# A change to a kernel

A Trainium2 kernel in raw Bass. Each change is traced through the code before it is run; then its result is given, and at the end why.

## The inputs

From the reference program:

~~~python
kernel_name = 'mk_gnn_ffn_d2_gnn_r32_1ab6b6'
~~~

The reference program's inputs, by name, type and shape:

~~~text
x: float32 [625, 768]
src: int32 [10000]
dst: int32 [10000]
L0_gnn_W1s: float32 [768, 768]
L0_gnn_b1s: float32 [768]
L0_gnn_W1d: float32 [768, 768]
L0_gnn_b1d: float32 [768]
L0_gnn_attn1: float32 [8, 96]
L0_gnn_ln1_w: float32 [768]
L0_gnn_ln1_b: float32 [768]
L0_gnn_Wos: float32 [768, 768]
L0_gnn_bos: float32 [768]
L0_gnn_Wod: float32 [768, 768]
L0_gnn_bod: float32 [768]
L0_gnn_attno: float32 [1, 768]
L0_gnn_lno_w: float32 [768]
L0_gnn_lno_b: float32 [768]
L0_ffn_wq: float32 [512, 768]
L0_ffn_bq: float32 [512]
L0_ffn_bn_gamma: float32 [512]
L0_ffn_bn_beta: float32 [512]
L0_ffn_bn_mean: float32 [512]
L0_ffn_bn_var: float32 [512]
L0_ffn_keys: float32 [4, 800, 128]
L0_ffn_w_down_tab: float32 [800, 1]
L0_ffn_w_up_tab: float32 [800, 1]
L0_ffn_a_w1: float32 [44, 16]
L0_ffn_a_w2: float32 [16, 44]
L0_ffn_a_w3: float32 [44, 16]
L0_ffn_s_w1: float32 [1024, 768]
L0_ffn_s_w2: float32 [768, 1024]
L0_ffn_s_w3: float32 [1024, 768]
L1_gnn_W1: float32 [768, 768]
L1_gnn_att_src1: float32 [768]
L1_gnn_att_dst1: float32 [768]
L1_gnn_b1: float32 [768]
L1_gnn_W2: float32 [768, 768]
L1_gnn_att_src2: float32 [768]
L1_gnn_att_dst2: float32 [768]
L1_gnn_b2: float32 [768]
L1_ffn_Wg: float32 [768, 4]
L1_ffn_bg: float32 [4]
L1_ffn_Wge: float32 [4, 768, 8]
L1_ffn_bge: float32 [4, 8]
L1_ffn_W1: float32 [32, 768, 96]
L1_ffn_b1: float32 [32, 96]
L1_ffn_W2: float32 [32, 96, 768]
L1_ffn_b2: float32 [32, 768]
~~~

## The kernel

This version passes the check below. Parts that the changes do not touch are left out, as marked.

~~~python
from contextlib import ExitStack
import numpy as np
import concourse.bass as bass
from concourse import mybir
F32 = mybir.dt.float32
BF16 = mybir.dt.bfloat16
FP16 = mybir.dt.float16
U32 = mybir.dt.uint32
ALU = mybir.AluOpType
ACT = mybir.ActivationFunctionType
AX = mybir.AxisListType.X
N, E, D = 625, 10000, 768
P = 125
TT = N // P
ET = E // P
KC = D // 128
HALF = D // 2
RING = 5
EG = ET // RING
BODY = 2 * RING
LAG = 11
HEADS = 8
TROWS = 128 * 3052
FILLW = 1526
KNN, PH, NKEY = 16, 4, 800
HK = PH * KNN
HIDA = 44
HIDS = 1024
EXP, MH = 32, 96
XH = EXP * MH
XC = XH // 128
NEG = -1.0e30
EPS = 1e-5
NPS = 3
def emit(nc, a, out):
    ctx = ExitStack()
    with ctx:
        arena = ctx.enter_context(nc.sbuf_tensor("arena", [128, 52900], F32))
        DB = [ctx.enter_context(nc.psum_tensor(f"DB{i}", [128, 1024], F32)) for i in range(4)]
        ACC = DB[3]
        def sem(name):
            return ctx.enter_context(nc.semaphore(name))
        def at(off, n, p=128):
            return arena[0:p, off:off + n]
        def at3(off, x, y, p=128):
            return arena[0:p, off:off + x * y].rearrange("p (x y) -> p x y", x=x)
        XRES = at3(0, TT, D, P)
        XN = at3(3840, TT, D, P)
        XT = at3(7680, KC, N)
        CNT = at3(11520, TT, N, P)
        NODE = at3(14720, TT, D, P)
        HACC = at3(18560, TT, D, P)
        WA = at3(22400, KC, D)
        WB = at3(27008, KC, D)
        BS, BD, LNW, LNB = (at(31616 + D * i, D, P) for i in range(4))
        PT = [at3(34688 + N * i, TT, P, P) for i in range(2)]
        LGS = at3(35938, EG + 1, RING * HEADS, P)
        TB = [at(36640 + 5000 * i, 5000, P) for i in range(2)]
        U = at3(36640, RING, D, P)
        V = at3(36640 + RING * D, RING, D, P)
        ZT = [at3(44320 + 750 * i, KC, P) for i in range(2)]
        OHS = [arena[0:P, 46640 + 313 * i:46640 + 313 * (i + 1)].bitcast(BF16)[:, 0:N] for i in range(2)]
        OHD = [arena[0:P, 47266 + 313 * i:47266 + 313 * (i + 1)].bitcast(BF16)[:, 0:N] for i in range(2)]
        IOTA = arena[0:P, 34688:34688 + 313].bitcast(FP16)[:, 0:N]
        IOTF = at(18560, N, P)
        CXS = arena[0:P, 36640:36640 + 4520].bitcast(BF16).rearrange("p (t n) -> p t n", t=ET)
        CXD = arena[0:P, 41160:41160 + 5000].bitcast(BF16).rearrange("p (t n) -> p t n", t=ET)
        MN = at3(46640, 2, D, P)
        FILL = at(48176, FILLW)
        ATR = at(48176, D, P)
        LGD = at(48176 + D, BODY, P)
        ATT = at3(49702, KC, HEADS)
        ATC = at(49750, KC)
        IDX = arena[0:P, 49760:49920].bitcast(U32).rearrange("p (a t) -> p a t", a=2)
        TIDX = arena[0:P, 49920:50000].bitcast(U32)
        IDF = at3(50000, 2, ET, P)
        TIF = at(50160, ET, P)
        ZERO = arena[0:P, 50250:50570].bitcast(BF16)
        WQ = at3(22400, KC, PH * 128)
        SW2 = at3(25472, 8, D)
        KEYS = at3(14720, PH, NKEY)
        SIL = [at(17920, N), at(51083, N)]
        OHB = at3(18560, HK, 32, P)
        V16, XDV, GAT, WDC, WUC = (at3(20608 + 320 * i, TT, HK, P) for i in range(5))
        GS = at3(31616, 8, N)
        SWR = at3(36616, 8, D)
        SC = [at(42760 + NKEY * i, NKEY, P) for i in range(2)]
        WK = at(44360, NKEY, P)
        OHA = at3(45160, HK, 32, P)
        OHAT = [at3(47208 + 1000 * i, 8, P) for i in range(2)]
        ZG = at3(49208, 2, N, 88)
        XDT = at(50458, N, HK)
# ... lines 93 to 95 left out
        TBL = at3(52188, 4, 64)
        QT = at3(3840, PH, N)
        SELP = at(6340, 1024, P)
        IDXK = arena[0:P, 7364:7428].bitcast(U32)
        IDA = arena[0:P, 7428:7492].bitcast(U32)
        IDB = arena[0:P, 7492:7556].bitcast(U32)
        IDKF = at3(7556, 1, HK, P)
        BNV = at3(52826, 5, PH)
        BNA = at(52846, PH)
        BNB = at(52850, PH)
        GB = [at(31616 + D * i, D, P) for i in range(6)]
        ASB = at(36224, N, P)
        EB = [at(36864 + 640 * i, N, P) for i in range(2)]
        PG = [at3(38144 + 640 * i, TT, P, P) for i in range(2)]
        DG = at3(39424, TT, P, P)
        MB = at3(40100, TT, N, P)
        JUNK = at(43300, D, P)
        HS = at3(11520, XC, N)
        W2 = at3(26520, XC, D)
        W1R = at3(44952, 4, D)
        SELE = at(48024, XH, EXP)
        B2 = at(51096, D, EXP)
        GT = [at(3840 + N * i, N) for i in range(2)]
        CT = at(5090, N, EXP)
        RT = at3(5720, TT, 36, P)
        RG = at3(5900, TT, 12, P)
        RE = at3(5960, TT * 4, 14, P)
        RGO = at3(6240, TT, 12, P)
        REO = at3(6300, TT * 4, 14, P)
        TOPG = at3(6580, TT, 8, P)
        TOPE = at3(6620, TT * 4, 8, P)
        REPG = at3(6780, TT, 8, P)
        REPE = at3(6820, TT * 4, 8, P)
        GV = at3(6980, TT, 4, P)
        EV = at3(7000, TT * 4, 8, P)
        GSM = at(7160, TT, P)
        ESM = at(7165, TT * 4, P)
        COMB = at3(7185, TT, EXP, P)
        B1C = at(7345, XC)
        BR = at(7370, 36, P)
        WR = at3(51864, KC, 36)
        IDENT = at(52444, P, P)
        IO32 = at(52570, 32, P)
        STATS = at3(52602, TT * 2, 6, P)
        MV = at3(52662, TT, 2, P)
        RSTD = at(52672, TT, P)
        MX = at3(52810, 2, HEADS, P)
        NMX = at3(52686, 2, HEADS, P)
        DEN = at3(52702, 2, HEADS, P)
        RDEN = at(52718, HEADS, P)
        SX = at(52726, TT, P)
        CMB = at(52731, TT, P)
        AS = at(52736, TT, P)
        AD = at(52741, TT, P)
        KM = at3(52746, TT, PH, P)
        KS = at3(52766, TT, PH, P)
        ONES = at(52786, 2, P)
        VARE = at(52788, TT, P)
        EXPN = at(52794, 6)
        BNR = at(52800, PH)
        MBONES = at(43225 + 843, P, P)
        FS = [nc.dram_tensor(f"src_rows{l}", (N, D), F32, kind="Internal").ap() for l in range(2)]
        FD = [nc.dram_tensor(f"dst_rows{l}", (N, D), F32, kind="Internal").ap() for l in range(2)]
        LT = [nc.dram_tensor(f"logits{l}", (TROWS, h), F32, kind="Internal").ap() for l, h in enumerate((HEADS, 1))]
        pe_done = sem("pe_done")
        copied = [sem(f"copied{i}") for i in range(NPS)]
        acc_free = sem("acc_free")
        dve_step, act_step, pool_step = sem("dve_step"), sem("act_step"), sem("pool_step")
# ... lines 164 to 167 left out
        var_ok, rstd_ok = sem("var_ok"), sem("rstd_ok")
# ... lines 169 to 174 left out
        feat = sem("feat")
# ... lines 176 to 179 left out
        lg_done, lg_copied = sem("lg_done"), sem("lg_copied")
        scattered = sem("scattered")
        tb_in = [sem("tb_in0"), sem("tb_in1")]
        negmax, exped, p_ready, pv_done = (sem(s) for s in ("negmax", "exped", "p_ready", "pv_done"))
# ... lines 184 to 193 left out
        w2_in, xb_in = sem("w2_in"), sem("xb_in")
        sele_ok, rt_ok, rexp, comb_ok = (sem(s) for s in ("sele_ok", "rt_ok", "rexp", "comb_ok"))
        y_out = sem("y_out")
        out_v = out.rearrange("(t p) d -> p t d", p=P)
        G, ngroups = {}, [0]
        def take(name, count):
            G[name] = ngroups[0]
            ngroups[0] += count
        for l in range(2):
# ... lines 203 to 206 left out
            take(f"pt{l}", TT * (HEADS if l == 0 else 1))
# ... lines 208 to 223 left out
        for l in range(2):
# ... lines 225 to 227 left out
            take(f"gt{l}", TT)
# ... lines 229 to 233 left out
        accs = {}
        n = 0
        for name in ("gat0", "gat1", "dense0", "dense1"):
            accs[name] = n
            n += TT
        def buf(g):
            return DB[g % NPS]
        def halves(b):
            return b[0:P, :].rearrange("p (a n) -> p a n", a=2)[:, :, 0:HALF]
        def split(ap):
            return ap.rearrange("p (a n) -> p a n", a=2)
        def tiles(b, p=128):
            return b[0:p, 0:640].rearrange("p (t n) -> p t n", t=TT)[:, :, 0:P]
        def nodes(ap):
            return ap.rearrange("p (t n) -> p t n", t=TT)
        def ready(eng, g):
            eng.wait_ge(pe_done, g + 1)
        def read_out(eng, g):
            eng.wait_ge(copied[g % NPS], g // NPS + 1)
        def all_read_out(eng, name, count):
            for g in range(max(0, count - NPS), count):
                read_out(eng, G[name] + g)
        def claim(pe, g):
            if g >= NPS:
                pe.wait_ge(copied[g % NPS], g // NPS)
        def claim_acc(pe, n):
            if n:
                pe.wait_ge(acc_free, n)
        LH = (HEADS, 1)
        PTB = (0, TT * HEADS)
        def cnt_main(i):
            return DB[1 + i // 2][0:P, 512 * (i % 2):512 * (i % 2) + 512] if i < 4 else DB[3][0:P, 0:512]
        def cnt_rest(i):
            return DB[3][0:P, 512 + 113 * i:512 + 113 * (i + 1)]
        block = ctx.enter_context(nc.Block())
        @block.sync
        def _(sp):
            def rows(w):
                return w.rearrange("(c p) n -> p c n", p=128)
            def bcast(v):
                return v.rearrange("(o n) -> o n", o=1).broadcast_to([P, v.shape[0]])
# ... lines 275 to 290 left out
            for l in range(2):
                for t in range(TT):
                    read_out(sp, G[f"proj{l}"] + 2 * t)
                    read_out(sp, G[f"proj{l}"] + 2 * t + 1)
                    sp.dma_start(FS[l][t * P:(t + 1) * P, :], NODE[:, t, :]).then_inc(rows_out, 16)
                    sp.dma_start(FD[l][t * P:(t + 1) * P, :], HACC[:, t, :]).then_inc(rows_out, 16)
                if l == 0:
                    sp.dma_start(WA, rows(a["Wos"])).then_inc(wa_in, 16)
                    sp.dma_start(WB, rows(a["Wod"])).then_inc(wb_in, 16)
                    sp.wait_ge(filled, 32)
                    sp.dma_start(ATR, bcast(a["attno"])).then_inc(atr_in, 16)
# ... lines 302 to 308 left out
                for i in range(TT):
                    n = TT * l + i
                    if i >= 2:
                        sp.wait_ge(pe_done, G[f"pt{l}"] + LH[l] * (i - 1))
# ... lines 313 to 341 left out
            for i, name in enumerate(("as1", "ad1", "gb1", "as2", "ad2", "gb2")):
                sp.dma_start(GB[i], bcast(a[name])).then_inc(gb_in, 16)
            sp.dma_start(WB, rows(a["G2"])).then_inc(wb_in, 16)
            sp.wait_ge(feat, 6 * TT)
            for m in range(XC):
                if m == 4:
                    sp.dma_start(B2, a["b2"]).then_inc(xb_in, 16)
                    sp.dma_start(WR, a["Wr"].rearrange("p (c n) -> p c n", c=KC)).then_inc(xb_in, 16)
                    all_read_out(sp, "xT5", KC)
                    sp.dma_start(BR, bcast(a["br"])).then_inc(xb_in, 16)
                    sp.dma_start(B1C, a["b1c"]).then_inc(xb_in, 16)
                    for c in range(3):
                        sp.dma_start(W2[:, 8 * c:8 * c + 8, :], rows(a["W2"])[:, 8 * c:8 * c + 8, :]).then_inc(w2_in, 16)
                if m >= 4:
                    sp.wait_ge(pe_done, G["exp"] + 2 * (m - 4) + 1)
# ... lines 357 to 363 left out
        def _(pool):
            steps = [0]
            def link(ins):
                steps[0] += 1
                ins.then_inc(pool_step, 1)
                pool.wait_ge(pool_step, steps[0])
# ... lines 370 to 382 left out
            def rsqrt_var(n):
                pool.wait_ge(var_ok, n + 1)
                pool.tensor_tensor(RSTD, VARE, EXPN[0:P, 0:TT], ALU.pow).then_inc(rstd_ok, 1)
# ... lines 386 to 389 left out
            for l in range(2):
                pool.wait_ge(rows_out, 32 * TT * (l + 1))
                if l == 0:
                    pool.wait_ge(pe_done, G["cx"] + 1)
                def scatter(t):
                    pool.wait_ge(lg_copied, t // RING + 2 if l == 0 else EG + 1 + t // RING + 1)
                    if ET * l + t:
                        pool.wait_ge(scattered, 16 * (ET * l + t))
                    pool.indirect_dma_start(
                        out=LT[l], out_offset=bass.IndirectOffsetOnAxis(ap=TIDX[:, t:t + 1], axis=0),
                        in_=LGS[:, t // RING + 1 - l, LH[l] * (t % RING):LH[l] * (t % RING + 1)], in_offset=None,
                    ).then_inc(scattered, 16)
                for t in range(ET):
                    r = t % RING
                    if t >= LAG:
                        scatter(t - LAG)
# ... lines 406 to 413 left out
                for t in range(ET - LAG, ET):
# ... lines 415 to 423 left out
            rsqrt_var(5)
            pool.wait_ge(feat, 6 * TT)
            link(pool.memset(SELE, 1.0))
            link(pool.affine_select(out=SELE, in_=SELE, compare_op=ALU.is_ge, fill=0.0, base=0,
                                    pattern=[[1, XH]], channel_multiplier=-MH))
            pool.affine_select(out=SELE, in_=SELE, compare_op=ALU.is_ge, fill=0.0, base=MH - 1,
                               pattern=[[-1, XH]], channel_multiplier=MH).then_inc(sele_ok, 1)
        @block.tensor
        def _(pe):
            mm = nc.tensor.matmul
            def turn_nodes(i, src):
                pe.wait_ge(feat, TT * (i + 1))
                for c in range(KC):
                    g = G[f"xT{i}"] + c
                    claim(pe, g)
                    for t in range(TT):
                        last = nc.tensor.transpose(buf(g)[:, 128 * t:128 * t + P], src[:, t, 128 * c:128 * (c + 1)], IDENT)
                    last.then_inc(pe_done, 1)
                all_read_out(pe, f"xT{i}", KC)
            def node_rows(g, t, w):
                claim(pe, g)
                for c in range(KC):
                    for s in range(2):
                        last = mm(buf(g)[0:P, 512 * s:512 * s + HALF], XT[:, c, t * P:(t + 1) * P],
                                  w[:, c, HALF * s:HALF * (s + 1)], start=c == 0, stop=c == KC - 1)
                last.then_inc(pe_done, 1)
            def wide_rows(g, chunks, lhs, rhs, m=128):
                claim(pe, g)
                for c in range(chunks):
                    for lo, hi, at0 in ((0, 4, 0), (4, 5, 512)):
                        o = buf(g)[0:m, at0:at0 + 128 * (hi - lo)].rearrange("p (t n) -> p t n", n=128)[:, :, 0:P]
                        last = mm(o, lhs(c), rhs(c)[:, lo * P:hi * P], start=c == 0, stop=c == chunks - 1)
                last.then_inc(pe_done, 1)
            def turn_tiles(g, src, p=P):
                claim(pe, g)
                for t in range(TT):
                    last = nc.tensor.transpose(buf(g)[0:p, 128 * t:128 * t + P], src(t), IDENT)
                last.then_inc(pe_done, 1)
            counts = [(cnt_main(i), i, 0, 512) for i in range(TT)] + [(cnt_rest(i), i, 512, N) for i in range(4)]
            banks = [DB[1][0:P, 0:512], DB[1][0:P, 512:1024], DB[2][0:P, 0:512], DB[2][0:P, 512:1024],
                     DB[3][0:P, 0:512], DB[3][0:P, 512:1024]]
            pe.wait_ge(consts, 4)
            for l in range(2):
# ... lines 467 to 479 left out
                if l == 0:
# ... lines 481 to 487 left out
                        def count(r, some):
                            for o, i, lo, hi in some:
                                last = mm(o, OHD[r % 2][:, i * P:(i + 1) * P], OHS[r % 2][:, lo:hi], start=False, stop=False)
                            return last
                        def turn(r, half):
                            pe.wait_ge(zt_copied, 2 * BODY * g + 2 * r + half + 2)
                            for c in range(3):
                                f = 128 * (3 * half + c)
                                last = nc.tensor.transpose(zps[:, c, 0:P], U[:, r % RING, f:f + 128], IDENT)
                            last.then_inc(zt_done, 1)
                        def logits(r):
                            pe.wait_ge(zt_copied, 2 * BODY * g + 2 * r + 4)
                            if r % RING == 0:
                                pe.wait_ge(lg_copied, 2 * g + r // RING + 1)
                            for c in range(KC):
                                o = 512 + nh * (r % RING)
                                last = mm(DB[0][0:P, o:o + nh], ZT[r % 2][:, c, :], ATT[:, c, :], start=c == 0, stop=c == KC - 1)
                            last.then_inc(lg_done, 1)
# ... lines 506 to 518 left out
                    pe.wait_ge(cnt_ok, 1)
                    pe.wait_ge(lg_copied, EG + 1)
                H, HD = LH[l], D // LH[l]
                heads = [(i, h) for i in range(TT) for h in range(H)]
                def turn_head(k):
                    i, h = heads[k]
                    pe.wait_ge(p_ready, PTB[l] + k + 1)
                    view = TB[i % 2][:, 0:N * H].rearrange("p (n h) -> p h n", h=H)[:, h, :]
                    turn_tiles(G[f"pt{l}"] + k, lambda t: view[:, t * P:(t + 1) * P])
                turn_head(0)
                for k, (i, h) in enumerate(heads):
                    if k + 1 < len(heads):
                        turn_head(k + 1)
                    read_out(pe, G[f"pt{l}"] + k)
                    if h == 0:
                        claim_acc(pe, accs[f"gat{l}"] + i)
                    pieces = [(512 * (h // 4) + HD * (h % 4), h * HD, HD)] if H > 1 else [(0, 0, HALF), (512, HALF, HALF)]
                    for o, f, w in pieces:
                        for j in range(TT):
                            last = mm(ACC[0:P, o:o + w], PT[k % 2][:, j, :], NODE[:, j, f:f + w], start=j == 0, stop=j == TT - 1)
                    last.then_inc(pv_done, 1)
            turn_nodes(2, XN)
            pe.wait_ge(ffn_in, 16)
# ... lines 542 to 605 left out
            for l in range(2):
# ... lines 607 to 614 left out
                for t in range(TT):
                    last = mm(buf(g)[0:P, 128 * t:128 * t + P], MBONES, DG[:, t, :], start=True, stop=True)
                last.then_inc(pe_done, 1)
                def turn_weights(i):
                    pe.wait_ge(p_ready, PTB[1] + TT + TT * l + i + 1)
                    turn_tiles(G[f"gt{l}"] + i, lambda t: EB[i % 2][:, t * P:(t + 1) * P])
                for i in range(TT):
                    turn_weights(i)
                    read_out(pe, G[f"gt{l}"] + i)
                    claim_acc(pe, accs[f"dense{l}"] + i)
                    for s in range(2):
                        for j in range(TT):
                            last = mm(ACC[0:P, 512 * s:512 * s + HALF], PG[i % 2][:, j, :],
                                      NODE[:, j, HALF * s:HALF * (s + 1)], start=j == 0, stop=j == TT - 1)
                    last.then_inc(pv_done, 1)
            turn_nodes(5, XN)
            g = G["route"]
            pe.wait_ge(xb_in, 64)
            claim(pe, g)
            for t in range(TT):
                for c in range(KC):
                    last = mm(buf(g)[0:P, 64 * t:64 * t + 36], XT[:, c, t * P:(t + 1) * P], WR[:, c, :], start=c == 0, stop=c == KC - 1)
            last.then_inc(pe_done, 1)
            pe.wait_ge(comb_ok, 1)
            turn_tiles(G["ct"], lambda t: COMB[:, t, :], EXP)
            pe.wait_ge(sele_ok, 1)
            read_out(pe, G["ct"])
            for m in range(XC):
# ... lines 643 to 645 left out
                wide_rows(G["exp"] + 2 * m + 1, 1, lambda c: SELE[:, 128 * m:128 * (m + 1)], lambda c: CT)
# ... lines 647 to 660 left out
        def _(act):
            steps = [0]
            def evac(g, dst, src):
                ready(act, g)
                act.activation(dst, src, ACT.Copy).then_inc(copied[g % NPS], 1)
            def evac_nodes(i):
                for c in range(KC):
                    g = G[f"xT{i}"] + c
                    evac(g, nodes(XT[:, c, :]), tiles(buf(g)))
            for l in range(2):
                evac_nodes(l)
                if l == 0:
                    act.activation(NMX[:, 0, 0:1], IDENT[:, 0:1], ACT.Copy).then_inc(zt_copied, 2)
                    with act.Fori(0, ET // BODY) as g:
                        for r in range(BODY):
                            act.wait_ge(lg_done, BODY * g + r + RING - 1)
                            for half in range(2):
                                act.wait_ge(zt_done, 2 * BODY * g + 2 * r + half + 1)
                                act.activation(ZT[r % 2][:, 3 * half:3 * half + 3, :],
                                               DB[0][:, 0:384].rearrange("p (c n) -> p c n", c=3)[:, :, 0:P],
                                               ACT.Copy).then_inc(zt_copied, 1)
                H = LH[l]
                def evac_head(k):
                    g = G[f"pt{l}"] + k
                    if PTB[l] + k >= 2:
                        act.wait_ge(pv_done, PTB[l] + k - 1)
                    evac(g, PT[k % 2], tiles(buf(g), P))
                def expm(i):
                    act.wait_ge(min_ok, TT * l + i + 1)
                    act.activation(MN[:, i % 2, :], MN[:, i % 2, :], ACT.Exp).then_inc(expm_ok, 1)
# ... lines 691 to 735 left out
            for l in range(2):
# ... lines 737 to 742 left out
                for i in range(TT):
                    n = TT * (2 + l) + i
                    act.wait_ge(negmax, n + 1)
                    act.activation(EB[i % 2], EB[i % 2], ACT.Exp, bias=NMX[:, i % 2, 0:1]).then_inc(exped, 1)
                    if i >= 2:
                        act.wait_ge(pv_done, PTB[1] + TT + TT * l + i - 1)
                    g = G[f"gt{l}"] + i
                    evac(g, PG[i % 2], tiles(buf(g), P))
            evac_nodes(5)
            act.wait_ge(rt_ok, 1)
            act.activation(GV, GV, ACT.Exp).then_inc(rexp, 1)
            act.activation(EV, EV, ACT.Exp).then_inc(rexp, 1)
            evac(G["ct"], nodes(CT), tiles(buf(G["ct"]), EXP))
            for m in range(XC):
# ... lines 757 to 762 left out
        def _(dve):
            steps = [0]
            def link(ins):
                steps[0] += 1
                ins.then_inc(dve_step, 1)
                dve.wait_ge(dve_step, steps[0])
# ... lines 769 to 801 left out
            IDG = IDF.rearrange("p a (g s) -> p a g s", s=BODY)
            for l in range(2):
# ... lines 804 to 814 left out
                def copy_logits(row):
                    return dve.tensor_scalar(row.rearrange("p a n -> p (a n)"), DB[0][0:P, 512:512 + RING * nh],
                                             1.0, None, ALU.mult).then_inc(lg_copied, 1)
# ... lines 818 to 856 left out
                H, HD = LH[l], D // LH[l]
                def elu(i):
                    dve.wait_ge(expm_ok, TT * l + i + 1)
                    if l == 0:
                        link(dve.scalar_tensor_tensor(out=MN[:, i % 2, :], in0=MN[:, i % 2, :], scalar=-1.0,
                                                      in1=XN[:, i, :], op0=ALU.add, op1=ALU.add))
                    else:
                        link(dve.tensor_scalar(MN[:, i % 2, :], MN[:, i % 2, :], -1.0, None, ALU.add))
                    link(dve.scalar_tensor_tensor(out=HACC[:, i, :], in0=HACC[:, i, :], scalar=0.0, in1=MN[:, i % 2, :],
                                                  op0=ALU.max, op1=ALU.add))
                def weigh(i, lo, hi):
                    for h in range(lo, hi):
                        dve.wait_ge(exped, PTB[l] + H * i + h + 1)
                        view = TB[i % 2][:, 0:N * H].rearrange("p (n h) -> p h n", h=H)[:, h, :]
                        dve.tensor_tensor_reduce(view, view, CNT[:, i, :], 1.0, 0.0, ALU.mult, ALU.add,
                                                 DEN[:, i % 2, h:h + 1]).then_inc(p_ready, 1)
                def peak(i):
                    dve.wait_ge(tb_in[i % 2], 16 * (3 * l + i // 2 + 1) if i % 2 == 0 else 16 * (2 * l + i // 2 + 1))
                    if H > 1:
                        link(dve.tensor_reduce(MX[:, i % 2, 0:H], TB[i % 2][:, 0:N * H].rearrange("p (n h) -> p h n", h=H), AX, ALU.max))
                    else:
                        link(dve.tensor_reduce(MX[:, i % 2, 0:1], TB[i % 2][:, 0:N], AX, ALU.max))
                    dve.tensor_scalar(NMX[:, i % 2, 0:H], MX[:, i % 2, 0:H], -1.0, None, ALU.mult).then_inc(negmax, 1)
                def out_rows(i):
                    dve.wait_ge(p_ready, PTB[l] + H * (i + 1))
                    link(dve.tensor_scalar(RDEN[:, 0:H], DEN[:, i % 2, 0:H], 1.0, None, ALU.max))
                    link(dve.reciprocal(RDEN[:, 0:H], RDEN[:, 0:H]))
                    dve.wait_ge(pv_done, PTB[l] + H * (i + 1))
                    if H > 1:
                        for s in range(2):
                            o = HACC[:, i, HALF * s:HALF * (s + 1)].rearrange("p (h d) -> p h d", h=4)
                            src = ACC[0:P, 512 * s:512 * s + HALF].rearrange("p (h d) -> p h d", h=4)
                            last = dve.tensor_tensor(o, src, RDEN[:, 4 * s:4 * s + 4].unsqueeze(2).to_broadcast([P, 4, HD]), ALU.mult)
                        last.then_inc(acc_free, 1)
                    else:
                        dve.tensor_scalar(split(HACC[:, i, :]), halves(ACC), RDEN[:, 0:1], None, ALU.mult).then_inc(acc_free, 1)
                    dve.wait_ge(acc_free, accs[f"gat{l}"] + i + 1)
                    dve.tensor_scalar(MN[:, i % 2, :], HACC[:, i, :], 0.0, None, ALU.min).then_inc(min_ok, 1)
                dve.wait_ge(rows_out, 32 * TT * (l + 1))
                peak(0)
# ... lines 897 to 933 left out
            def pick(g, t, q):
                ready(dve, g)
                prod = SELP.rearrange("p (k v b) -> p k v b", k=16, v=2)
                dve.tensor_tensor(prod, buf(g)[0:P, :].rearrange("p (k v b) -> p k v b", k=16, v=2),
                                       OHB[:, 16 * q:16 * q + 16, :].unsqueeze(2).to_broadcast([P, 16, 2, 32]), ALU.mult)\
                   .then_inc(copied[g % NPS], 1)
                read_out(dve, g)
                dve.tensor_reduce(WDC[:, t, 16 * q:16 * q + 16], prod[:, :, 0, :], AX, ALU.add)
                link(dve.tensor_reduce(WUC[:, t, 16 * q:16 * q + 16], prod[:, :, 1, :], AX, ALU.add))
# ... lines 943 to 1014 left out
            for l in range(2):
# ... lines 1016 to 1025 left out
                def edge_logits(i):
                    e = EB[i % 2]
                    if i >= 2:
                        ready(dve, G[f"gt{l}"] + i - 2)
                    link(dve.tensor_scalar(e, ASB, AD[:, i:i + 1], None, ALU.add))
                    link(dve.scalar_tensor_tensor(out=e, in0=e, scalar=0.2, in1=e, op0=ALU.mult, op1=ALU.max))
                    link(dve.tensor_tensor(e, e, MB[:, i, :], ALU.add))
                    link(dve.tensor_reduce(MX[:, i % 2, 0:1], e, AX, ALU.max))
                    dve.tensor_scalar(NMX[:, i % 2, 0:1], MX[:, i % 2, 0:1], -1.0, None, ALU.mult).then_inc(negmax, 1)
                def edge_weights(i):
                    e = EB[i % 2]
                    dve.wait_ge(exped, PTB[1] + TT + TT * l + i + 1)
                    dve.tensor_tensor_reduce(e, e, CNT[:, i, :], 1.0, 0.0, ALU.mult, ALU.add, DEN[:, i % 2, 0:1]).then_inc(p_ready, 1)
                def node_out(i):
                    dve.wait_ge(p_ready, PTB[1] + TT + TT * l + i + 1)
                    link(dve.reciprocal(RDEN[:, 0:1], DEN[:, i % 2, 0:1]))
                    n = accs[f"dense{l}"] + i
                    dve.wait_ge(pv_done, PTB[1] + TT + TT * l + i + 1)
                    dve.scalar_tensor_tensor(out=split(HACC[:, i, :]), in0=halves(ACC), scalar=RDEN[:, 0:1], in1=split(bias),
                                             op0=ALU.mult, op1=ALU.add).then_inc(acc_free, 1)
                    dve.wait_ge(acc_free, n + 1)
                    if l == 0:
                        dve.tensor_scalar(XN[:, i, :], HACC[:, i, :], 0.0, None, ALU.max).then_inc(feat, 1)
                    else:
                        link(dve.tensor_tensor(XRES[:, i, :], XRES[:, i, :], HACC[:, i, :], ALU.add))
# ... lines 1051 to 1099 left out
            dve.tensor_tensor(COMB.rearrange("p t (g e) -> p (t g) e", g=4), EV,
                              ESM.unsqueeze(2).to_broadcast([P, 4 * TT, 8]), ALU.mult).then_inc(comb_ok, 1)
# ... lines 1102 to 1140 left out
def kernel(**inputs):
# ... lines 1142 to 1145 left out
    for name, v in _layout({k: np.asarray(v) for k, v in inputs.items()}).items():
# ... lines 1147 to 1150 left out
        args[name] = nc.dram_tensor("in_" + name, v.shape, mybir.dt.from_np(v.dtype), kind="ExternalInput").ap()
    out = nc.dram_tensor("out_0", (N, D), F32, kind="ExternalOutput").ap()
# ... lines 1153 to 1156 left out
~~~

## The check

Each version is built for the chip and then run in the instruction-level simulator with its race detector on. The run must end, and the outputs must be finite and agree with the reference within bounds. A version can fail by a data race, a semaphore race, a deadlock, NaN or inf, wrong values, a read of memory that it has not written, or a refusal by the build. The simulator fills memory that was never written with NaN and refuses most reads of bytes that still belong to an earlier tile.

## Change 1, to the kernel above

~~~diff
--- before.py
+++ after.py
@@ -18,7 +18,7 @@
 RING = 5
 EG = ET // RING
 BODY = 2 * RING
-LAG = 11
+LAG = (11, 9)
 HEADS = 8
 TROWS = 128 * 3052
 FILLW = 1526
@@ -113,10 +113,13 @@
         HS = at3(11520, XC, N)
         W2 = at3(26520, XC, D)
         W1R = at3(44952, 4, D)
-        SELE = at(48024, XH, EXP)
-        B2 = at(51096, D, EXP)
+        SELE = arena[0:3 * EXP, 48024:48024 + XH // 2].bitcast(BF16)
+        CTB = arena[0:3 * EXP, 49560:49873].bitcast(BF16)[:, 0:N]
+        C3 = at3(49880, TT, 3 * EXP, P)
+        CPB = arena[0:P, 50360:50440].bitcast(BF16).rearrange("p (t e) -> p t e", t=TT)
+        B2 = at(51096, D, 3 * EXP)
         GT = [at(3840 + N * i, N) for i in range(2)]
-        CT = at(5090, N, EXP)
+        CT = at(5090, N, 3 * EXP)
         RT = at3(5720, TT, 36, P)
         RG = at3(5900, TT, 12, P)
         RE = at3(5960, TT * 4, 14, P)
@@ -131,8 +134,8 @@
         GSM = at(7160, TT, P)
         ESM = at(7165, TT * 4, P)
         COMB = at3(7185, TT, EXP, P)
-        B1C = at(7345, XC)
-        BR = at(7370, 36, P)
+        BR = at(52080, 36, P)
+        B1C = at(52116, XC)
         WR = at3(51864, KC, 36)
         IDENT = at(52444, P, P)
         IO32 = at(52570, 32, P)
@@ -192,19 +195,28 @@
         diag_ok = sem("diag_ok")
         w1_in = [sem(f"w1_in{i}") for i in range(4)]
         w2_in, xb_in = sem("w2_in"), sem("xb_in")
-        sele_ok, rt_ok, rexp, comb_ok = (sem(s) for s in ("sele_ok", "rt_ok", "rexp", "comb_ok"))
+        sele_ok, rt_ok, rexp, comb_ok, ctb_ok = (sem(s) for s in ("sele_ok", "rt_ok", "rexp", "comb_ok", "ctb_ok"))
         y_out = sem("y_out")
         out_v = out.rearrange("(t p) d -> p t d", p=P)
         G, ngroups = {}, [0]
         def take(name, count):
             G[name] = ngroups[0]
             ngroups[0] += count
+        def take_weights(turned, rows):
+            for i in range(TT):
+                take((turned, i), 1)
+                if i:
+                    take((rows, i - 1), 1)
+            take((rows, TT - 1), 1)
         for l in range(2):
             take(f"xT{l}", KC)
             take(f"proj{l}", 2 * TT)
             if l == 0:
                 take("cx", 1)
-            take(f"pt{l}", TT * (HEADS if l == 0 else 1))
+            if l == 0:
+                take("pt0", TT * HEADS)
+            else:
+                take_weights("pt1", "pv1")
         take("xT2", KC)
         take("q", PH)
         sched = []
@@ -225,17 +237,12 @@
             take(f"xT{3 + l}", KC)
             take(f"h{l}", TT)
             take(f"asb{l}", 1)
-            take(f"gt{l}", TT)
+            take_weights(f"gt{l}", f"gv{l}")
         take("xT5", KC)
         take("route", 1)
         take("ct", 1)
         take("exp", 2 * XC)
         take("y", TT)
-        accs = {}
-        n = 0
-        for name in ("gat0", "gat1", "dense0", "dense1"):
-            accs[name] = n
-            n += TT
         def buf(g):
             return DB[g % NPS]
         def halves(b):
@@ -260,7 +267,7 @@
             if n:
                 pe.wait_ge(acc_free, n)
         LH = (HEADS, 1)
-        PTB = (0, TT * HEADS)
+        p_first = [TT * n for n in (0, HEADS, HEADS + 1, HEADS + 2)]
         def cnt_main(i):
             return DB[1 + i // 2][0:P, 512 * (i % 2):512 * (i % 2) + 512] if i < 4 else DB[3][0:P, 0:512]
         def cnt_rest(i):
@@ -294,6 +301,7 @@
                     read_out(sp, G[f"proj{l}"] + 2 * t + 1)
                     sp.dma_start(FS[l][t * P:(t + 1) * P, :], NODE[:, t, :]).then_inc(rows_out, 16)
                     sp.dma_start(FD[l][t * P:(t + 1) * P, :], HACC[:, t, :]).then_inc(rows_out, 16)
+                sp.wait_ge(lg_copied, (EG + 1) * l + 2)
                 if l == 0:
                     sp.dma_start(WA, rows(a["Wos"])).then_inc(wa_in, 16)
                     sp.dma_start(WB, rows(a["Wod"])).then_inc(wb_in, 16)
@@ -309,7 +317,7 @@
                 for i in range(TT):
                     n = TT * l + i
                     if i >= 2:
-                        sp.wait_ge(pe_done, G[f"pt{l}"] + LH[l] * (i - 1))
+                        sp.wait_ge(pe_done, G["pt0"] + HEADS * (i - 1) if l == 0 else G[("pt1", i - 2)] + 1)
                     sp.dma_start(TB[i % 2][:, 0:w], LT[l][i * P * N:(i + 1) * P * N, :]
                                  .rearrange("(p n) h -> p (n h)", p=P)).then_inc(tb_in[i % 2], 16)
                 if l == 0:
@@ -342,14 +350,14 @@
             for i, name in enumerate(("as1", "ad1", "gb1", "as2", "ad2", "gb2")):
                 sp.dma_start(GB[i], bcast(a[name])).then_inc(gb_in, 16)
             sp.dma_start(WB, rows(a["G2"])).then_inc(wb_in, 16)
-            sp.wait_ge(feat, 6 * TT)
+            for k in range(3):
+                sp.dma_start(B2[EXP * k:EXP * (k + 1), :], a["b2"]).then_inc(xb_in, 16)
+            sp.dma_start(WR, a["Wr"].rearrange("p (c n) -> p c n", c=KC)).then_inc(xb_in, 16)
+            sp.dma_start(BR, bcast(a["br"])).then_inc(xb_in, 16)
+            sp.dma_start(B1C, a["b1c"]).then_inc(xb_in, 16)
             for m in range(XC):
                 if m == 4:
-                    sp.dma_start(B2, a["b2"]).then_inc(xb_in, 16)
-                    sp.dma_start(WR, a["Wr"].rearrange("p (c n) -> p c n", c=KC)).then_inc(xb_in, 16)
-                    all_read_out(sp, "xT5", KC)
-                    sp.dma_start(BR, bcast(a["br"])).then_inc(xb_in, 16)
-                    sp.dma_start(B1C, a["b1c"]).then_inc(xb_in, 16)
+                    sp.wait_ge(feat, 6 * TT)
                     for c in range(3):
                         sp.dma_start(W2[:, 8 * c:8 * c + 8, :], rows(a["W2"])[:, 8 * c:8 * c + 8, :]).then_inc(w2_in, 16)
                 if m >= 4:
@@ -391,6 +399,7 @@
                 pool.wait_ge(rows_out, 32 * TT * (l + 1))
                 if l == 0:
                     pool.wait_ge(pe_done, G["cx"] + 1)
+                lag = LAG[l]
                 def scatter(t):
                     pool.wait_ge(lg_copied, t // RING + 2 if l == 0 else EG + 1 + t // RING + 1)
                     if ET * l + t:
@@ -401,8 +410,8 @@
                     ).then_inc(scattered, 16)
                 for t in range(ET):
                     r = t % RING
-                    if t >= LAG:
-                        scatter(t - LAG)
+                    if t >= lag:
+                        scatter(t - lag)
                     if t >= RING and l == 0:
                         pool.wait_ge(zt_done, 2 * (t - RING + 1))
                     if t >= RING and l == 1:
@@ -411,7 +420,7 @@
                         pool.indirect_dma_start(
                             out=dst[:, r, :], out_offset=None, in_=table,
                             in_offset=bass.IndirectOffsetOnAxis(ap=IDX[:, k, t:t + 1], axis=0)).then_inc(gath[r], 16)
-                for t in range(ET - LAG, ET):
+                for t in range(ET - lag, ET):
                     scatter(t)
                 rsqrt_var(l + 1)
             rsqrt_var(3)
@@ -421,13 +430,16 @@
             pool.wait_ge(bnv_ok, 1)
             pool.tensor_tensor(BNA, BNR, EXPN[:, 0:PH], ALU.pow).then_inc(bnr_ok, 1)
             rsqrt_var(4)
+            pool.wait_ge(feat, 4 * TT)
+            link(pool.memset(SELE, 1.0))
+            for k in range(3):
+                part = SELE[EXP * k:EXP * (k + 1), :]
+                link(pool.affine_select(out=part, in_=part, compare_op=ALU.is_ge, fill=0.0, base=0,
+                                        pattern=[[1, XH]], channel_multiplier=-MH))
+                pool.affine_select(out=part, in_=part, compare_op=ALU.is_ge, fill=0.0, base=MH - 1,
+                                   pattern=[[-1, XH]], channel_multiplier=MH).then_inc(sele_ok, 1)
+            pool.wait_ge(sele_ok, 3)
             rsqrt_var(5)
-            pool.wait_ge(feat, 6 * TT)
-            link(pool.memset(SELE, 1.0))
-            link(pool.affine_select(out=SELE, in_=SELE, compare_op=ALU.is_ge, fill=0.0, base=0,
-                                    pattern=[[1, XH]], channel_multiplier=-MH))
-            pool.affine_select(out=SELE, in_=SELE, compare_op=ALU.is_ge, fill=0.0, base=MH - 1,
-                               pattern=[[-1, XH]], channel_multiplier=MH).then_inc(sele_ok, 1)
         @block.tensor
         def _(pe):
             mm = nc.tensor.matmul
@@ -459,6 +471,22 @@
                 for t in range(TT):
                     last = nc.tensor.transpose(buf(g)[0:p, 128 * t:128 * t + P], src(t), IDENT)
                 last.then_inc(pe_done, 1)
+            def weighted_rows(turned, rows, first, weights, slots):
+                def turn_weights(i):
+                    pe.wait_ge(p_ready, first + i + 1)
+                    turn_tiles(G[(turned, i)], lambda t: weights(i)[:, t * P:(t + 1) * P])
+                turn_weights(0)
+                for i in range(TT):
+                    if i + 1 < TT:
+                        turn_weights(i + 1)
+                    read_out(pe, G[(turned, i)])
+                    g = G[(rows, i)]
+                    claim(pe, g)
+                    for s in range(2):
+                        for j in range(TT):
+                            last = mm(buf(g)[0:P, 512 * s:512 * s + HALF], slots[i % 2][:, j, :],
+                                      NODE[:, j, HALF * s:HALF * (s + 1)], start=j == 0, stop=j == TT - 1)
+                    last.then_inc(pe_done, 1)
             counts = [(cnt_main(i), i, 0, 512) for i in range(TT)] + [(cnt_rest(i), i, 512, N) for i in range(4)]
             banks = [DB[1][0:P, 0:512], DB[1][0:P, 512:1024], DB[2][0:P, 0:512], DB[2][0:P, 512:1024],
                      DB[3][0:P, 0:512], DB[3][0:P, 512:1024]]
@@ -518,24 +546,26 @@
                     last.then_inc(cnt_done, 1)
                     pe.wait_ge(cnt_ok, 1)
                     pe.wait_ge(lg_copied, EG + 1)
-                H, HD = LH[l], D // LH[l]
-                heads = [(i, h) for i in range(TT) for h in range(H)]
+                if l == 1:
+                    weighted_rows("pt1", "pv1", p_first[1], lambda i: TB[i % 2], PT)
+                    continue
+                HD = D // HEADS
+                heads = [(i, h) for i in range(TT) for h in range(HEADS)]
                 def turn_head(k):
                     i, h = heads[k]
-                    pe.wait_ge(p_ready, PTB[l] + k + 1)
-                    view = TB[i % 2][:, 0:N * H].rearrange("p (n h) -> p h n", h=H)[:, h, :]
-                    turn_tiles(G[f"pt{l}"] + k, lambda t: view[:, t * P:(t + 1) * P])
+                    pe.wait_ge(p_ready, k + 1)
+                    view = TB[i % 2].rearrange("p (n h) -> p h n", h=HEADS)[:, h, :]
+                    turn_tiles(G["pt0"] + k, lambda t: view[:, t * P:(t + 1) * P])
                 turn_head(0)
                 for k, (i, h) in enumerate(heads):
                     if k + 1 < len(heads):
                         turn_head(k + 1)
-                    read_out(pe, G[f"pt{l}"] + k)
+                    read_out(pe, G["pt0"] + k)
                     if h == 0:
-                        claim_acc(pe, accs[f"gat{l}"] + i)
-                    pieces = [(512 * (h // 4) + HD * (h % 4), h * HD, HD)] if H > 1 else [(0, 0, HALF), (512, HALF, HALF)]
-                    for o, f, w in pieces:
-                        for j in range(TT):
-                            last = mm(ACC[0:P, o:o + w], PT[k % 2][:, j, :], NODE[:, j, f:f + w], start=j == 0, stop=j == TT - 1)
+                        claim_acc(pe, i)
+                    o, f = 512 * (h // 4) + HD * (h % 4), h * HD
+                    for j in range(TT):
+                        last = mm(ACC[0:P, o:o + HD], PT[k % 2][:, j, :], NODE[:, j, f:f + HD], start=j == 0, stop=j == TT - 1)
                     last.then_inc(pv_done, 1)
             turn_nodes(2, XN)
             pe.wait_ge(ffn_in, 16)
@@ -615,35 +645,25 @@
                 for t in range(TT):
                     last = mm(buf(g)[0:P, 128 * t:128 * t + P], MBONES, DG[:, t, :], start=True, stop=True)
                 last.then_inc(pe_done, 1)
-                def turn_weights(i):
-                    pe.wait_ge(p_ready, PTB[1] + TT + TT * l + i + 1)
-                    turn_tiles(G[f"gt{l}"] + i, lambda t: EB[i % 2][:, t * P:(t + 1) * P])
-                for i in range(TT):
-                    turn_weights(i)
-                    read_out(pe, G[f"gt{l}"] + i)
-                    claim_acc(pe, accs[f"dense{l}"] + i)
-                    for s in range(2):
-                        for j in range(TT):
-                            last = mm(ACC[0:P, 512 * s:512 * s + HALF], PG[i % 2][:, j, :],
-                                      NODE[:, j, HALF * s:HALF * (s + 1)], start=j == 0, stop=j == TT - 1)
-                    last.then_inc(pv_done, 1)
+                weighted_rows(f"gt{l}", f"gv{l}", p_first[2 + l], lambda i: EB[i % 2], PG)
             turn_nodes(5, XN)
             g = G["route"]
-            pe.wait_ge(xb_in, 64)
+            pe.wait_ge(xb_in, 96)
             claim(pe, g)
             for t in range(TT):
                 for c in range(KC):
                     last = mm(buf(g)[0:P, 64 * t:64 * t + 36], XT[:, c, t * P:(t + 1) * P], WR[:, c, :], start=c == 0, stop=c == KC - 1)
             last.then_inc(pe_done, 1)
             pe.wait_ge(comb_ok, 1)
-            turn_tiles(G["ct"], lambda t: COMB[:, t, :], EXP)
-            pe.wait_ge(sele_ok, 1)
+            turn_tiles(G["ct"], lambda t: C3[:, t, :], 3 * EXP)
+            pe.wait_ge(sele_ok, 3)
             read_out(pe, G["ct"])
+            pe.wait_ge(ctb_ok, 1)
             for m in range(XC):
                 pe.wait_ge(w1_in[m % 4], 16 * (m // 4 + 1))
                 w = W1R[:, m % 4, :].rearrange("p (c n) -> p c n", c=KC)
                 wide_rows(G["exp"] + 2 * m, KC, lambda c: w[:, c, :], lambda c: XT[:, c, :])
-                wide_rows(G["exp"] + 2 * m + 1, 1, lambda c: SELE[:, 128 * m:128 * (m + 1)], lambda c: CT)
+                wide_rows(G["exp"] + 2 * m + 1, 1, lambda c: SELE[:, 128 * m:128 * (m + 1)], lambda c: CTB)
             all_read_out(pe, "exp", 2 * XC)
             pe.wait_ge(w2_in, 48)
             for t in range(TT):
@@ -681,9 +701,11 @@
                                                ACT.Copy).then_inc(zt_copied, 1)
                 H = LH[l]
                 def evac_head(k):
-                    g = G[f"pt{l}"] + k
-                    if PTB[l] + k >= 2:
-                        act.wait_ge(pv_done, PTB[l] + k - 1)
+                    if l == 0 and k >= 2:
+                        act.wait_ge(pv_done, k - 1)
+                    if l == 1 and k >= 2:
+                        ready(act, G[("pv1", k - 2)])
+                    g = G["pt0"] + k if l == 0 else G[("pt1", k)]
                     evac(g, PT[k % 2], tiles(buf(g), P))
                 def expm(i):
                     act.wait_ge(min_ok, TT * l + i + 1)
@@ -745,14 +767,16 @@
                     act.wait_ge(negmax, n + 1)
                     act.activation(EB[i % 2], EB[i % 2], ACT.Exp, bias=NMX[:, i % 2, 0:1]).then_inc(exped, 1)
                     if i >= 2:
-                        act.wait_ge(pv_done, PTB[1] + TT + TT * l + i - 1)
-                    g = G[f"gt{l}"] + i
+                        ready(act, G[(f"gv{l}", i - 2)])
+                    g = G[(f"gt{l}", i)]
                     evac(g, PG[i % 2], tiles(buf(g), P))
             evac_nodes(5)
             act.wait_ge(rt_ok, 1)
             act.activation(GV, GV, ACT.Exp).then_inc(rexp, 1)
             act.activation(EV, EV, ACT.Exp).then_inc(rexp, 1)
-            evac(G["ct"], nodes(CT), tiles(buf(G["ct"]), EXP))
+            evac(G["ct"], nodes(CT), tiles(buf(G["ct"]), 3 * EXP))
+            read_out(act, G["ct"])
+            act.activation(CTB, CT, ACT.Copy).then_inc(ctb_ok, 1)
             for m in range(XC):
                 g = G["exp"] + 2 * m
                 if m >= 2:
@@ -866,7 +890,7 @@
                                                   op0=ALU.max, op1=ALU.add))
                 def weigh(i, lo, hi):
                     for h in range(lo, hi):
-                        dve.wait_ge(exped, PTB[l] + H * i + h + 1)
+                        dve.wait_ge(exped, p_first[l] + H * i + h + 1)
                         view = TB[i % 2][:, 0:N * H].rearrange("p (n h) -> p h n", h=H)[:, h, :]
                         dve.tensor_tensor_reduce(view, view, CNT[:, i, :], 1.0, 0.0, ALU.mult, ALU.add,
                                                  DEN[:, i % 2, h:h + 1]).then_inc(p_ready, 1)
@@ -878,19 +902,23 @@
                         link(dve.tensor_reduce(MX[:, i % 2, 0:1], TB[i % 2][:, 0:N], AX, ALU.max))
                     dve.tensor_scalar(NMX[:, i % 2, 0:H], MX[:, i % 2, 0:H], -1.0, None, ALU.mult).then_inc(negmax, 1)
                 def out_rows(i):
-                    dve.wait_ge(p_ready, PTB[l] + H * (i + 1))
+                    dve.wait_ge(p_ready, p_first[l] + H * (i + 1))
                     link(dve.tensor_scalar(RDEN[:, 0:H], DEN[:, i % 2, 0:H], 1.0, None, ALU.max))
                     link(dve.reciprocal(RDEN[:, 0:H], RDEN[:, 0:H]))
-                    dve.wait_ge(pv_done, PTB[l] + H * (i + 1))
                     if H > 1:
+                        dve.wait_ge(pv_done, H * (i + 1))
                         for s in range(2):
                             o = HACC[:, i, HALF * s:HALF * (s + 1)].rearrange("p (h d) -> p h d", h=4)
                             src = ACC[0:P, 512 * s:512 * s + HALF].rearrange("p (h d) -> p h d", h=4)
                             last = dve.tensor_tensor(o, src, RDEN[:, 4 * s:4 * s + 4].unsqueeze(2).to_broadcast([P, 4, HD]), ALU.mult)
                         last.then_inc(acc_free, 1)
+                        dve.wait_ge(acc_free, i + 1)
                     else:
-                        dve.tensor_scalar(split(HACC[:, i, :]), halves(ACC), RDEN[:, 0:1], None, ALU.mult).then_inc(acc_free, 1)
-                    dve.wait_ge(acc_free, accs[f"gat{l}"] + i + 1)
+                        g = G[("pv1", i)]
+                        ready(dve, g)
+                        dve.tensor_scalar(split(HACC[:, i, :]), halves(buf(g)), RDEN[:, 0:1], None, ALU.mult)\
+                           .then_inc(copied[g % NPS], 1)
+                        read_out(dve, g)
                     dve.tensor_scalar(MN[:, i % 2, :], HACC[:, i, :], 0.0, None, ALU.min).then_inc(min_ok, 1)
                 dve.wait_ge(rows_out, 32 * TT * (l + 1))
                 peak(0)
@@ -1026,7 +1054,7 @@
                 def edge_logits(i):
                     e = EB[i % 2]
                     if i >= 2:
-                        ready(dve, G[f"gt{l}"] + i - 2)
+                        ready(dve, G[(f"gt{l}", i - 2)])
                     link(dve.tensor_scalar(e, ASB, AD[:, i:i + 1], None, ALU.add))
                     link(dve.scalar_tensor_tensor(out=e, in0=e, scalar=0.2, in1=e, op0=ALU.mult, op1=ALU.max))
                     link(dve.tensor_tensor(e, e, MB[:, i, :], ALU.add))
@@ -1034,16 +1062,16 @@
                     dve.tensor_scalar(NMX[:, i % 2, 0:1], MX[:, i % 2, 0:1], -1.0, None, ALU.mult).then_inc(negmax, 1)
                 def edge_weights(i):
                     e = EB[i % 2]
-                    dve.wait_ge(exped, PTB[1] + TT + TT * l + i + 1)
+                    dve.wait_ge(exped, p_first[2 + l] + i + 1)
                     dve.tensor_tensor_reduce(e, e, CNT[:, i, :], 1.0, 0.0, ALU.mult, ALU.add, DEN[:, i % 2, 0:1]).then_inc(p_ready, 1)
                 def node_out(i):
-                    dve.wait_ge(p_ready, PTB[1] + TT + TT * l + i + 1)
+                    dve.wait_ge(p_ready, p_first[2 + l] + i + 1)
                     link(dve.reciprocal(RDEN[:, 0:1], DEN[:, i % 2, 0:1]))
-                    n = accs[f"dense{l}"] + i
-                    dve.wait_ge(pv_done, PTB[1] + TT + TT * l + i + 1)
-                    dve.scalar_tensor_tensor(out=split(HACC[:, i, :]), in0=halves(ACC), scalar=RDEN[:, 0:1], in1=split(bias),
-                                             op0=ALU.mult, op1=ALU.add).then_inc(acc_free, 1)
-                    dve.wait_ge(acc_free, n + 1)
+                    g = G[(f"gv{l}", i)]
+                    ready(dve, g)
+                    dve.scalar_tensor_tensor(out=split(HACC[:, i, :]), in0=halves(buf(g)), scalar=RDEN[:, 0:1], in1=split(bias),
+                                             op0=ALU.mult, op1=ALU.add).then_inc(copied[g % NPS], 1)
+                    read_out(dve, g)
                     if l == 0:
                         dve.tensor_scalar(XN[:, i, :], HACC[:, i, :], 0.0, None, ALU.max).then_inc(feat, 1)
                     else:
@@ -1097,8 +1125,15 @@
             link(dve.tensor_tensor(GV, GV, GSM.unsqueeze(2).to_broadcast([P, TT, 4]), ALU.mult))
             gflat = GV.rearrange("p t g -> p (t g)")
             link(dve.tensor_tensor(ESM, ESM, gflat, ALU.mult))
-            dve.tensor_tensor(COMB.rearrange("p t (g e) -> p (t g) e", g=4), EV,
-                              ESM.unsqueeze(2).to_broadcast([P, 4 * TT, 8]), ALU.mult).then_inc(comb_ok, 1)
+            link(dve.tensor_tensor(COMB.rearrange("p t (g e) -> p (t g) e", g=4), EV,
+                                   ESM.unsqueeze(2).to_broadcast([P, 4 * TT, 8]), ALU.mult))
+            for k in range(3):
+                link(dve.tensor_copy(CPB, COMB))
+                last = dve.tensor_copy(C3[:, :, EXP * k:EXP * (k + 1)], CPB)
+                if k < 2:
+                    link(last)
+                    link(dve.tensor_tensor(COMB, COMB, C3[:, :, EXP * k:EXP * (k + 1)], ALU.subtract))
+            last.then_inc(comb_ok, 1)
             for m in range(XC):
                 g = G["exp"] + 2 * m + 1
                 ready(dve, g)
~~~

### Trace

1. Hunks in order, without judgement.
- `LAG` becomes (11, 9), per layer.
- SELE becomes bf16 on 96 partitions. CTB, C3 and CPB are new. B2 and CT grow to 96 partitions. BR and B1C move.
- `ctb_ok` is new. `take_weights` interleaves turned and row groups. `accs` and `PTB` go, and `p_first` arrives.
- SP gains an `lg_copied` wait and a new TB wait. B2, WR, BR, B1C and the first four W1 loads come earlier.
- Pool builds SELE in three parts, earlier.
- PE gains `weighted_rows` for gat1 and both dense layers. ACC stays for gat0 only.
- ACT waits on row groups and makes CTB. DVE reads `buf(g)` and splits COMB.

2. Addresses.
- SELE takes 48024 + 1536 = 49560, and CTB ends at 49873.
- C3 takes 49880 + 5·96 = 50360, and CPB ends at 50440.
- B2 takes 51096 + 768 = 51864, WR ends at 52080, BR at 52116 and B1C at 52140. TBL starts at 52188.
- CT ends at 5715, below RT at 5720, and GT ends at 5090.
- W1R ends at 48024. The final-phase ranges are disjoint.

3. Group order. `take_weights` gives t0, t1, r0, t2, r1, t3, r2, t4, r3, r4. PE issues t0, then t(i+1) and r(i) for each i, and r4 last. That is the same order, so `ready` at g+1 names the right increment. Could ACT and DVE increments on one `copied` semaphore cross? Group g+3 passes `claim` only after group g was copied, so each count has one source.

4. Cycles in gat1. t3 at relative position 5 claims the buffer of r0 and needs `out_rows(0)`. r0 was issued after t1, and the old code had `claim_acc` before r1, which already preceded t3. The new wait is later than the old one. Lookahead over heads already existed there, so no new cycle arises.

5. Cycles in the dense layers. Old PE ran turn(i), then rows(i). Now turn(1) precedes rows(0), so `p_ready` 47 (45+1+1) must arrive before `node_out(0)` can finish. DVE therefore has to issue `edge_weights(1)` before `node_out(0)`. The driver that calls these is among the left-out lines and is unchanged, so the point stays open.
- ACT does not block it. exp(1) follows the evacuation of t0, which needs only t0.
- The evacuation of t2 waits for r0, issued before t2. t3 claims r0, t4 claims r1 and r4 claims r2, all satisfiable if `node_out` trails by one.

6. Slot reuse.
- PG[i%2] is rewritten after `ready(act, G[(f"gv{l}", i - 2)])`.
- EB is rewritten after `ready(dve, G[(f"gt{l}", i - 2)])`.
- PT at l == 1, k = 0 and 1 loses its wait for `pv_done` 39 and 40. `evac` still waits for the pt1 group, which PE issues after all gat0 matmuls. The Trainium skill states that matmuls start and complete in program order, so the old reads are finished.

7. Counts. `p_first` = [0, 40, 45, 50], equal to PTB[l] for the gat layers and to PTB[1]+TT+TT·l = 45 and 50 for the dense ones. `acc_free` now counts only gat0: `claim_acc(pe, i)` against i+1. `xb_in` has six DMAs, 96, and PE waits for 96. BR and B1C readers printed or implied follow the route and exp groups, which PE issues after that wait.

8. Lag 9 in layer 1. At t = 9, `scatter(0)` needs `lg_copied` 18 while edges 0..8 are gathered. At t = 14, `scatter(5)` needs 19 while 0..13 are gathered. At the end t = 79 scatters 70 and the tail scatters 71..79. With a copy per five edges this holds. If the DVE copied only after edge 9 it would hang. That loop is left out, while the threshold `t // RING + 1` speaks for a copy per ring.

9. SP's `lg_copied` waits are 2 and 19. Layer 0 needs rows and ATT. Layer 1 needs ATR, issued during l == 0. Neither printed dependency comes from a load placed after the wait.

10. Early loads. W1R, B2 and WR cover FFN scratch, among it OHA, OHAT and SIL[1]. Is that scratch still read? Dense-phase buffers MB, JUNK and MBONES end at 44193, below 44952. The loads follow the GB loads, which overwrite GS, and the G2 load, which overwrites SW2. That closes SIL[1] as far as its consumer GS goes. For OHA and OHAT the earlier SP waits are left out, so this stays a risk.

11. SELE. Pool waits for `feat` 4·TT, after the FFN output is normalised, so the OHAT and ZG readers are done. `rsqrt_var(5)` belongs to the norm after dense1, so the order on Pool makes no cycle. Each part starts at partition 0, 32 or 64. The first select is linked, the second reads after it, and `sele_ok` reaches 3. Row 32k+e must select expert e. That holds if the channel index starts at the operand's own first partition, which the Trainium skill does not say.

12. Split of COMB. Each trip rounds COMB to CPB, copies it to C3 and subtracts. Every dependent pair passes `link`, and the third copy carries `comb_ok`. Three bf16 parts hold about 24 bits, so a matmul over 96 partitions with 0/1 weights restores fp32. CT holds the parts exactly, so CTB is exact too. B2 repeated three times lets CT by B2 sum the same parts.

13. CT and CTB. The transpose output is [96, 125] at 128t, evacuated with 96 partitions. `read_out(act, G["ct"])` precedes the CTB copy, and PE waits `ctb_ok` 1 before reading. Both matmul operands are bf16 on 96 partitions. C3 at 49880 overlaps only old index data and ZG, whose readers ended phases earlier.

14. PSUM. Row groups occupy both banks of `buf(g)`, columns 0..383 and 512..895. Each half starts its own bank, and its heads are not interleaved within a bank. DVE reads only after `ready`, and the next writer claims the buffer.

15. Weighing. No printed line fails. The riskiest new access is the dense lookahead: turn(1) ahead of rows(0) depends on an unseen DVE order, with DEN and EB doubled by i % 2 fitting a trailing `node_out`. `claim(pe, g)` with `copied[g % NPS]` closes the buffer side. The forecast is a pass, with deadlock as the main alternative and a race from the early W1R load next.

Verdict before the run: it passes the check (chance of passing: 71 in 100).

### Result

The version passed the check.

## Why change 1 passed

A near version failed with a data race:

~~~text
RaceCondition: Serialization hazard (Pool instruction with Q7 core 0 reading SBUF partitions 64-79 then Pool instruction with Q7 core 4 reading SBUF partitions 64-79): the earlier instruction is Pool instruction #511 and engine Pool is only synchronized with Pool instructions through #510 when the current instruction issues; two Q7 cores both reading, or both writing, the same 16 SBUF partitions at the same time can corrupt data and hang the Pool engine (seen on trn2 hardware). Make the Pool engine wait for the earlier instruction's completion before it issues the current one.
Earlier instruction:
[cut]
~~~

From that version to this one:

~~~diff
--- before.py
+++ after.py
@@ -439,4 +439,5 @@
                 pool.affine_select(out=part, in_=part, compare_op=ALU.is_ge, fill=0.0, base=MH - 1,
                                    pattern=[[-1, XH]], channel_multiplier=MH).then_inc(sele_ok, 1)
+            pool.wait_ge(sele_ok, 3)
             rsqrt_var(5)
         @block.tensor
~~~

The easiest place to break is the seam between the SELE build and the next Pool instruction. The last trip's second `affine_select` works on `SELE[64:96]`. It carries `sele_ok` but is not passed through `link`, so nothing else makes Pool wait for it.

Q7 cores are counted from the operand's start partition, so core 0 reads partitions 64-79 there. `rsqrt_var(5)` then reads `VARE` and `EXPN[0:P, 0:TT]` from partition 0, so core 4 reads 64-79. Its wait on `var_ok` comes from another chain and says nothing about that select.

`pool.wait_ge(sele_ok, 3)` closes this. Only the three selects raise `sele_ok`, once each, so 3 means all have completed. Without that line the near version failed. #511 is likely that last select, and "through #510" fits the linked select before it.

Between trips, the unlinked select and the next one both use cores 0 and 1, but on different partitions, so no block is shared.

The deciding rule, that two cores may not read the same 16 partitions at once, comes from the message. The Trainium skill's GPSIMD reference states the basis: consecutive Pool instructions are not a barrier between cores.

On a chip. No chip run of this version is shown, and a pass in the simulator leaves that open.

The trace in hindsight. The forecast was right, but no step tested the seam that the near version broke. Step 11 came closest: it noted starts 0, 32 and 64 and that `sele_ok` reaches 3, yet of `rsqrt_var(5)`, which follows the unlinked last select on Pool, it asked only about a cycle. Step 15 named the dense lookahead as riskiest instead.

Step 13 is false in "overlaps only old index data and ZG": C3 spans 49880 to 50360, and `ZERO` starts at 50250, so it is overlapped too. Step 12 is false in "Each trip rounds COMB to CPB, copies it to C3 and subtracts": the subtraction stands under `if k < 2`, so the third trip only rounds and copies. Step 10 leaves `WK` out of the scratch under W1R: `WK` spans 44360 to 45160 and W1R starts at 44952.

Steps 5, 8, 9 and 10 rest on left-out lines, as do the reader claims in steps 7 and 11 and the B2 product in step 12. The pass settles, for the simulator, the dense lookahead order, lag 9 and the early W1R load.

To carry over. When a change adds Pool instructions on operands that start above partition 0, recount the Q7 cores from each start. Then check that Pool waits for the last one's completion before a Pool instruction with another start reads the same 16-partition block.
